# A change to a kernel

A Trainium2 kernel in raw Bass. Each change is traced through the code before it is run; then its result is given, and at the end why.

## The inputs

From the reference program:

~~~python
kernel_name = 'mk_macaron_d1_jaxref_r8_ad4abf'
_drawn_inputs = setup_inputs
def setup_inputs(seed: int=0):
    np.random.seed(seed)
    _w = jnp.asarray
    def _L0_attn_setup():
        import jax, jax.numpy as jnp
        import numpy as np
        B, N, D = (4, 512, 128)
        EPS = 1e-05
        key = jax.random.key(seed)
        kx, kq, kk, kv, ka, kg, ko = jax.random.split(key, 7)
        s = D ** (-0.5)
        return {'x': jax.random.normal(kx, (B, N, D), dtype=jnp.float32), 'gamma': jnp.ones((D,), dtype=jnp.float32), 'wq': jax.random.normal(kq, (D, D), dtype=jnp.float32) * s, 'wk': jax.random.normal(kk, (D, D), dtype=jnp.float32) * s, 'wv': jax.random.normal(kv, (D, D), dtype=jnp.float32) * s, 'wa': jax.random.normal(ka, (D, 2 * D), dtype=jnp.float32) * s, 'wg': jax.random.normal(kg, (D, D), dtype=jnp.float32) * s, 'wo': jax.random.normal(ko, (D, D), dtype=jnp.float32) * s}
    _L0_attn_in = _L0_attn_setup()
    def _L0_ffn_setup():
        import jax, jax.numpy as jnp
        import numpy as np
        B, S, D, E, H = (2, 128, 128, 16, 256)
        TOP_K = 2
        TEMP = 1.0
        key = jax.random.key(seed)
        ks = jax.random.split(key, 4)
        sc_d = 1.0 / np.sqrt(D)
        sc_h = 1.0 / np.sqrt(H)
        return {'x': jax.random.normal(ks[0], (B, S, D), dtype=jnp.float32), 'Wr': jax.random.normal(ks[1], (D, E), dtype=jnp.float32) * sc_d, 'br': jnp.zeros((E,), dtype=jnp.float32), 'W1': jax.random.normal(ks[2], (E, D, H), dtype=jnp.float32) * sc_d, 'b1': jnp.zeros((E, H), dtype=jnp.float32), 'W2': jax.random.normal(ks[3], (E, H, D), dtype=jnp.float32) * sc_h, 'b2': jnp.zeros((E, D), dtype=jnp.float32)}
    _L0_ffn_in = _L0_ffn_setup()
    _d = {'L0_attn_x': _L0_attn_in['x'], 'L0_attn_gamma': _L0_attn_in['gamma'], 'L0_attn_wq': _L0_attn_in['wq'], 'L0_attn_wk': _L0_attn_in['wk'], 'L0_attn_wv': _L0_attn_in['wv'], 'L0_attn_wa': _L0_attn_in['wa'], 'L0_attn_wg': _L0_attn_in['wg'], 'L0_attn_wo': _L0_attn_in['wo'], 'L0_ffn_Wr': _L0_ffn_in['Wr'], 'L0_ffn_br': _L0_ffn_in['br'], 'L0_ffn_W1': _L0_ffn_in['W1'], 'L0_ffn_b1': _L0_ffn_in['b1'], 'L0_ffn_W2': _L0_ffn_in['W2'], 'L0_ffn_b2': _L0_ffn_in['b2']}
    _x0 = _d['L0_attn_x']
    _d['L0_attn_x'] = jax.random.normal(jax.random.fold_in(jax.random.key(seed), 1), (32, 256, 128), dtype=_x0.dtype)
    del _x0
    return _d
def setup_inputs(seed=0):
    import zlib
    import numpy as np
    out = dict(_drawn_inputs(seed))
    spreads = {'L0_attn_gamma': (1.0, 0.2),
     'L0_ffn_br': (0.0, 0.1),
     'L0_ffn_b1': (0.0, 0.1),
     'L0_ffn_b2': (0.0, 0.1)}
    factors = {}
    for name, (base, spread) in spreads.items():
        noise = np.random.default_rng([zlib.crc32(name.encode()), seed]).standard_normal(out[name].shape)
        drawn = base * np.exp(spread * noise) if base else spread * noise
        out[name] = jnp.asarray(drawn.astype(out[name].dtype))
    for name, factor in factors.items():
        out[name] = (out[name] * factor).astype(out[name].dtype)
    return out
~~~

## The kernel

This version passes the check below. Parts that the changes do not touch are left out, as marked.

~~~python
import concourse.bass as bass
from concourse import mybir
from contextlib import ExitStack
P = 128
D = 128
B, N = 32, 256
E, H = 16, 256
G = 4
T = B * N // G // P
C = N // T
BG = B // G
NT = 2 * T + E
NP = NT // 2
SLOTS = 4
EPS = 1e-5
TINY = 1e-18
ORDER = [("R", 0, 0), ("R", 0, 1), ("E", 0, 0), ("R", 0, 2), ("C", 0, 0), ("A", 0), ("E", 0, 1), ("A2", 0),
         ("A3", 0), ("R", 1, 0), ("R", 0, 3), ("C", 0, 1), ("A", 1), ("E", 1, 0), ("A2", 1), ("A3", 1), ("R", 1, 1),
         ("E", 0, 2), ("C", 1, 0), ("C", 0, 2), ("A", 2), ("E", 1, 1), ("A2", 2), ("A3", 2), ("R", 1, 2),
         ("E", 0, 3), ("C", 1, 1), ("C", 0, 3), ("A", 3), ("E", 1, 2), ("A2", 3), ("A3", 3), ("R", 1, 3),
         ("C", 1, 2), ("E", 1, 3), ("C", 1, 3)]
def build(nc, x, gamma, wq, wk, wv, wa, wg, wo, wr, br, w1, b1, w2, b2, out):
    f32, bf16, i32, u32 = mybir.dt.float32, mybir.dt.bfloat16, mybir.dt.int32, mybir.dt.uint32
    ALU = mybir.AluOpType
    ACT = mybir.ActivationFunctionType
    AX = mybir.AxisListType
    ds = bass.ds
    add, sub, mult = ALU.add, ALU.subtract, ALU.mult
    x_v = x.rearrange("(g b) (c l) d -> g (b c) l d", g=G, l=T)
    out_v = out.rearrange("(g b) (c l) d -> g (b c) l d", g=G, l=T)
    rows_in = [nc.dram_tensor(f"rows_in{g}", (NT * P, D), f32, kind="Internal").ap() for g in range(G)]
    rows_out = [nc.dram_tensor(f"rows_out{g}", (NT * P, D), f32, kind="Internal").ap() for g in range(G)]
    bias1_parts = nc.dram_tensor("bias1_parts", (3, E, H), bf16, kind="Internal").ap()
    bias2_parts = nc.dram_tensor("bias2_parts", (3, E, D), bf16, kind="Internal").ap()
    kind_no = {}
    psum_before = {}
    seen, last = {}, None
    for st in ORDER:
        kind_no[st] = seen.get(st[0], 0)
# ... lines 40 to 43 left out
    with ExitStack() as ctx:
        def sb(name, shape, dt):
            return ctx.enter_context(nc.sbuf_tensor(name, shape, dt))
        def sem(name):
            return ctx.enter_context(nc.semaphore(name))
        X = sb("X", [P, G, T, D], f32)
        XL = sb("XL", [P, 2, T, D], f32)
        W1 = sb("W1", [P, E * H], f32)
        W2 = sb("W2", [P, E * H], f32)
        B1R = sb("B1R", [3, E * H], bf16)
        B2R = sb("B2R", [3, E * D], bf16)
        WA = sb("WA", [P, 6, D], f32)
        WO = sb("WO", [P, D], f32)
        WR = sb("WR", [P, E], f32)
        BR = sb("BR", [P, E], f32)
        GM = sb("GM", [P, 1], f32)
        GS = sb("GS", [P, 1], f32)
        ident = sb("ident", [P, P], f32)
        onesf = sb("onesf", [P, P], f32)
        before = sb("before", [P, P], bf16)
        ones = sb("ones", [P, P], bf16)
        iota_i = sb("iota_i", [P, NT], i32)
        iota_f = sb("iota_f", [P, NT], f32)
        keep = sb("keep", [P, E, T + 1], f32)
        IDX = sb("IDX", [P, G, T, 2], u32)
        WGT = sb("WGT", [P, G, 2, T], f32)
        TE = sb("TE", [1, G, NT], i32)
        stats = sb("stats", [P, T, 6], f32)
        m2 = sb("m2", [P, T], f32)
        df = sb("df", [P, T], f32)
# ... lines 74 to 79 left out
        XT = sb("XT", [P, T * D], f32)
        LG = sb("LG", [P, T, E], f32)
        MX = sb("MX", [P, T, 8], f32)
        IX = sb("IX", [P, T, 8], u32)
        IXF = sb("IXF", [P, T, 2], f32)
# ... lines 85 to 95 left out
        tef = sb("tef", [1, NT], f32)
        xs = sb("xs", [P, SLOTS, 2, D], f32)
        xsT = sb("xsT", [P, 2, 2 * P], f32)
        hid = sb("hid", [P, 2, 2 * H], f32)
        hidT = sb("hidT", [P, 2, 4 * P], f32)
        eo = sb("eo", [P, SLOTS, 2, D], f32)
        got = sb("got", [P, SLOTS, 2, D], f32)
        kv = sb("kv", [P, T * P], f32)
        cr = sb("cr", [P, T, P], f32)
        ci = sb("ci", [P, T, P], f32)
        qg = sb("qg", [P, T * P], f32)
        S = sb("S", [P, T, 4, P], f32)
        scratch = sb("scratch", [P, 1024], f32)
        K = sb("K", [P, 2, BG, C], f32)
        k1 = sb("k1", [P, 2, BG], f32)
        k2 = sb("k2", [P, 2, BG], f32)
        S_flat = S[:].rearrange("p l f c -> p (l f c)")
        W = T * P
        tmp = [S_flat[:, i * W:(i + 1) * W] for i in range(4)]
        XN = kv[:].rearrange("p (l d) -> p l d", l=T)
        zeros = kv[:]
        b1f, b2f = S_flat[0:E, 0:H], S_flat[0:E, H:H + D]
        b1r, b2r = S_flat[0:E, 512:512 + H], S_flat[0:E, 512 + H:512 + H + D]
        b1p = S_flat[0:E, 1024:2048].bitcast(bf16)[:, 0:3 * H].rearrange("e (k h) -> e k h", k=3)
        b2p = S_flat[0:E, 2048:3072].bitcast(bf16)[:, 0:3 * D].rearrange("e (k h) -> e k h", k=3)
        hot = scratch[:, 0:512].rearrange("p (k t e) -> p k t e", k=2, t=T)
        sel = scratch[:, 512:1024].rearrange("p (k t e) -> p k t e", k=2, t=T)
        tcmp = scratch[0:1, 0:NT * E].rearrange("p (t e) -> p t e", t=NT)
        t1 = scratch[:, 0:512].rearrange("p (a r c) -> p a r c", a=2, r=2)
        t2 = scratch[:, 512:1024].rearrange("p (a r c) -> p a r c", a=2, r=2)
        ps = [ctx.enter_context(nc.psum_tensor(f"bank{i}", [P, 512], f32)) for i in range(8)]
        x_in = [sem(f"x_in{g}") for g in range(G)]
        zeroed = [sem(f"zeroed{g}") for g in range(G)]
        w_in, ew_in, bias_in, parts_out, bias_rows = sem("w_in"), sem("ew_in"), sem("bias_in"), sem("parts_out"), sem("bias_rows")
        consts, zero_ready, parts_ready = sem("consts"), sem("zero_ready"), sem("parts_ready")
        dve_chain, pool_chain = sem("dve_chain"), sem("pool_chain")
        rank_read, x_added, gs_ready = sem("rank_read"), sem("x_added"), sem("gs_ready")
        xl_ready, xt_ps, xt_sb, logits_ps = sem("xl_ready"), sem("xt_ps"), sem("xt_sb"), sem("logits_ps")
        gap_ready, gap_exp, mask_ready, rank_ps, rows_ready = (sem("gap_ready"), sem("gap_exp"), sem("mask_ready"),
                                                             sem("rank_ps"), sem("rows_ready"))
        scattered = [sem(f"scattered{i}") for i in range(2)]
        xs_in = [sem(f"xs_in{i}") for i in range(SLOTS)]
        eo_out = [sem(f"eo_out{i}") for i in range(SLOTS)]
        xsT_ps, xsT_sb, hid_ps, hid_sb = sem("xsT_ps"), sem("xsT_sb"), sem("hid_ps"), sem("hid_sb")
        hidT_ps, hidT_sb, eo_ps, eo_sb = sem("hidT_ps"), sem("hidT_sb"), sem("eo_ps"), sem("eo_sb")
        got_in = [sem(f"got_in{i}") for i in range(SLOTS)]
        combined = sem("combined")
        xn_ready, xnT_ps, xnT_sb = sem("xn_ready"), sem("xnT_ps"), sem("xnT_sb")
        proj_ps, proj_act, proj_dve = sem("proj_ps"), sem("proj_act"), sem("proj_dve")
        r2_ready, r_ready, m_ready, sg_ready = sem("r2_ready"), sem("r_ready"), sem("m_ready"), sem("sg_ready")
        y_ready, wo_ps, stored = sem("y_ready"), sem("wo_ps"), sem("stored")
        block = ctx.enter_context(nc.Block())
        small_weights, expert_weights = 9 * 16, 3 * 16
        @block.sync
        def _(sp):
            sp.dma_start(X[:, 0, :, :], x_v[0]).then_inc(x_in[0], 16)
            sp.dma_start(b1f, b1).then_inc(bias_in, 16)
            sp.dma_start(b2f, b2).then_inc(bias_in, 16)
            sp.dma_start(WR[:], wr).then_inc(w_in, 16)
            sp.dma_start(BR[:], br.partition_broadcast(P)).then_inc(w_in, 16)
            sp.dma_start(GM[:], gamma.rearrange("(d o) -> d o", o=1)).then_inc(w_in, 16)
            for i, w in enumerate((wq, wg, wk, wv)):
                sp.dma_start(WA[:, i, :], w).then_inc(w_in, 16)
            sp.dma_start(WA[:, 4:6, :], wa.rearrange("d (a c) -> d a c", a=2)).then_inc(w_in, 16)
            sp.dma_start(WO[:], wo).then_inc(w_in, 16)
            sp.dma_start(X[:, 1, :, :], x_v[1]).then_inc(x_in[1], 16)
            sp.wait_ge(zero_ready, 1)
            for g in range(G):
                half = NT * P * D // (P * T * D)
                for i in range(half):
                    sp.dma_start(rows_in[g][i * P * T:(i + 1) * P * T, :].rearrange("(p t) d -> p (t d)", p=P),
                                 zeros).then_inc(zeroed[g], 16)
                if g == 0:
                    sp.dma_start(W1[:].rearrange("d (e h) -> d e h", e=E), w1.rearrange("e d h -> d e h")).then_inc(ew_in, 16)
                    sp.dma_start(W2[:].rearrange("h (e c o) -> h e c o", e=E, c=2)[:, :, 0, :],
                                 w2.rearrange("e (c h) o -> c h e o", c=2)[0]).then_inc(ew_in, 16)
                    sp.dma_start(W2[:].rearrange("h (e c o) -> h e c o", e=E, c=2)[:, :, 1, :],
                                 w2.rearrange("e (c h) o -> c h e o", c=2)[1]).then_inc(ew_in, 16)
                    sp.wait_ge(parts_ready, 1)
                    sp.dma_start(bias1_parts.rearrange("k e h -> e k h"), b1p).then_inc(parts_out, 16)
                    sp.dma_start(bias2_parts.rearrange("k e h -> e k h"), b2p).then_inc(parts_out, 16)
                    sp.wait_ge(parts_out, 32)
                    sp.dma_start(B1R[:], bias1_parts.rearrange("k e h -> k (e h)")).then_inc(bias_rows, 16)
                    sp.dma_start(B2R[:], bias2_parts.rearrange("k e h -> k (e h)")).then_inc(bias_rows, 16)
                if g + 2 < G:
                    sp.dma_start(X[:, g + 2, :, :], x_v[g + 2]).then_inc(x_in[g + 2], 16)
            def pair_rows(t, i):
                return t[ds(i * 2 * P, 2 * P), :].rearrange("(q p) d -> p q d", p=P)
            def experts(n, f, g):
                def load(i, q, u, waits=True):
                    if waits:
                        sp.wait_ge(xsT_ps, n * NP + i - SLOTS + 1)
                    sp.dma_start(xs[:, u, :, :], pair_rows(rows_in[g], i)).then_inc(xs_in[u], 16)
                def store(i):
                    sp.wait_ge(eo_sb, n * NP + i + 1)
                def put(i, u):
                    store(i)
                    sp.dma_start(pair_rows(rows_out[g], i), eo[:, u, :, :]).then_inc(eo_out[u], 16)
                rn = kind_no[("R", f, g)]
                sp.wait_ge(scattered[rn % 2], 16 * 2 * T * (rn // 2 + 1))
                for i in range(8):
                    load(i, i // SLOTS, i % SLOTS, n > 0 or i >= SLOTS)
                    if i >= 6:
                        put(i - 6, (i - 6) % SLOTS)
                with sp.Fori(2, NP // SLOTS) as q:
                    for u in range(SLOTS):
                        load(q * SLOTS + u, q, u)
                        put(q * SLOTS + (u - 6), (u - 6) % SLOTS)
                for i in range(NP - 6, NP):
                    put(i, i % SLOTS)
            waiting = []
            for st in ORDER:
                if st[0] == "E":
# ... lines 209 to 222 left out
        def _(pool):
            chain = [0]
            def link(ins):
                chain[0] += 1
                ins.then_inc(pool_chain, 1)
                pool.wait_ge(pool_chain, chain[0])
# ... lines 229 to 240 left out
            def scatter(n, f, g):
                pool.wait_ge(rows_ready, n + 1)
                pool.wait_ge(zeroed[g], 16 * (NT // T))
                for j in range(T):
                    for k in range(2):
                        pool.indirect_dma_start(rows_in[g], bass.IndirectOffsetOnAxis(IDX[:, g, j, k:k + 1], 0),
                                                XL[:, n % 2, j, :], None).then_inc(scattered[n % 2], 16)
            def gather(n, en, f, g):
                for u in range(SLOTS):
                    pool.wait_ge(eo_out[u], 16 * (NP // SLOTS) * (en + 1))
                for j in range(T):
                    u = j % SLOTS
                    if n * T + j >= SLOTS:
                        pool.wait_ge(combined, n * T + j - SLOTS + 1)
                    for k in range(2):
                        pool.indirect_dma_start(got[:, u, k, :], None, rows_out[g],
                                                bass.IndirectOffsetOnAxis(IDX[:, g, j, k:k + 1], 0)).then_inc(got_in[u], 16)
            for st in ORDER:
                if st[0] == "R":
# ... lines 260 to 263 left out
        def _(act):
            def route(n, f, g):
                for i in range(4):
                    act.wait_ge(xt_ps, 4 * n + i + 1)
                    act.activation(XT[:, i * 512:(i + 1) * 512], ps[i][:], ACT.Copy).then_inc(xt_sb, 1)
                act.wait_ge(gap_ready, n + 1)
                act.activation(gexp[:], gap[:], ACT.Exp).then_inc(gap_exp, 1)
            def experts(n):
                at = n * NP
                def gelu(m, v):
                    act.wait_ge(hid_ps, at + m + 1)
                    act.activation(hid[:, v, :], ps[2 + v][:], ACT.Gelu).then_inc(hid_sb, 1)
                def move_hidT(m, v):
                    act.wait_ge(hidT_ps, at + m + 1)
                    act.activation(hidT[:, v, :], ps[4 + v][:], ACT.Copy).then_inc(hidT_sb, 1)
                def move_eo(m, u, q=None):
                    act.wait_ge(eo_ps, at + m + 1)
                    if q is not None:
                        act.wait_ge(eo_out[u], 16 * (n * (NP // SLOTS) + q))
                    ins = act.activation(eo[:, u, :, :].rearrange("p a b -> p (a b)"), ps[6 + u % 2][:, 0:256], ACT.Copy)
                    ins.then_inc(eo_sb, 1)
                    return ins
                def move_xsT(m, v):
                    act.wait_ge(xsT_ps, at + m + 1)
                    act.activation(xsT[:, v, :], ps[v][:, 0:256], ACT.Copy).then_inc(xsT_sb, 1)
                def step(m, u, q, static):
                    if not static or m < NP:
                        gelu(m, u % 2)
                    if not static or 1 <= m <= NP:
                        move_hidT(m - 1, (u - 1) % 2)
                    if not static or m >= 2:
                        late = q + (u - 2) // SLOTS
                        move_eo(m - 2, (u - 2) % SLOTS, late if not static or late + n > 0 else None)
                    if not static or m + 2 < NP:
                        move_xsT(m + 2, u % 2)
                move_xsT(0, 0)
                move_xsT(1, 1)
                for m in range(2 * SLOTS):
                    step(m, m % SLOTS, m // SLOTS, True)
                with act.Fori(2, NP // SLOTS - 1) as q:
                    for u in range(SLOTS):
                        step(q * SLOTS + u, u, q, False)
                for m in range(NP - SLOTS, NP + 2):
                    step(m, m % SLOTS, m // SLOTS, True)
            def attention(n, g):
                for i in range(4):
                    act.wait_ge(xnT_ps, 4 * n + i + 1)
                    act.activation(XT[:, i * 512:(i + 1) * 512], ps[i][:], ACT.Copy, scale=GS[:, 0:1]).then_inc(xnT_sb, 1)
                for blk in range(4):
                    cols = slice(blk * 512, (blk + 1) * 512)
                    steps = slice(blk * 4, blk * 4 + 4)
                    def bank(w):
                        return ps[(4 + blk * 6 + w) % 8]
                    def there(w):
                        act.wait_ge(proj_ps, 24 * n + 6 * blk + w + 1)
                    there(0)
                    act.activation(qg[:, cols], bank(0)[:], ACT.Copy).then_inc(proj_act, 1)
                    there(1)
                    act.activation(tmp[3][:, cols], bank(1)[:], ACT.Copy).then_inc(proj_act, 1)
                    there(2)
                    act.activation(kv[:, cols], bank(2)[:], ACT.Copy).then_inc(proj_act, 1)
                    there(4)
                    act.activation(cr[:, steps, :].rearrange("p a b -> p (a b)"), bank(4)[:], ACT.Copy)
                    act.activation(tmp[0][:, cols], bank(4)[:], ACT.Square).then_inc(proj_act, 1)
                    there(5)
                    act.activation(ci[:, steps, :].rearrange("p a b -> p (a b)"), bank(5)[:], ACT.Copy)
                    act.activation(tmp[1][:, cols], bank(5)[:], ACT.Square).then_inc(proj_act, 1)
                act.wait_ge(r2_ready, n + 1)
                act.activation(tmp[2], tmp[0], ACT.Sqrt).then_inc(r_ready, 1)
                act.wait_ge(r_ready, n + 1)
                act.activation(tmp[1], tmp[2], ACT.Sigmoid).then_inc(m_ready, 1)
                act.activation(XT[:], tmp[3], ACT.Silu).then_inc(sg_ready, 1)
# ... lines 336 to 346 left out
        def _(pe):
            def free_banks(st):
                old = psum_before[st]
                if old is None:
                    return
                done = kind_no[old] + 1
                if old[0] == "R":
                    pe.wait_ge(rank_read, done)
                if old[0] == "E":
                    pe.wait_ge(eo_sb, NP * done)
                if old[0] == "A":
                    pe.wait_ge(proj_act, 20 * done)
                    pe.wait_ge(proj_dve, 4 * done)
                if old[0] == "A3":
                    pe.wait_ge(x_added, 4 * done)
# ... lines 362 to 381 left out
            def experts(st, n, f, g):
                at = n * NP
                free_banks(st)
                pe.wait_ge(rows_ready, kind_no[("R", f, g)] + 1)
                if n == 0:
                    pe.wait_ge(bias_rows, 32)
                    pe.wait_ge(ew_in, expert_weights)
                def expert(m, q):
                    return pe.value_load(TE[0:1, g, ds(2 * m + q, 1)], min_val=0, max_val=E - 1)
                def turn_x(m, u, q):
                    pe.wait_ge(xs_in[u], 16 * (n * (NP // SLOTS) + q + 1))
                    for a in range(2):
                        ins = pe.transpose(ps[u % 2][:, a * P:(a + 1) * P], xs[:, u, a, :], ident[:])
                    ins.then_inc(xsT_ps, 1)
                def up(m, v):
                    pair = [expert(m, a) for a in range(2)]
                    pe.wait_ge(xsT_sb, at + m + 1)
                    for a, e in enumerate(pair):
                        o = ps[2 + v][:, a * H:(a + 1) * H]
                        pe.matmul(o, xsT[:, v, a * P:(a + 1) * P], W1[:, ds(e * H, H)], start=True, stop=False)
                        ins = pe.matmul(o, ones[0:3, :], B1R[:, ds(e * H, H)], start=False, stop=True)
                    ins.then_inc(hid_ps, 1)
                def turn_h(m, v):
                    pe.wait_ge(hid_sb, at + m + 1)
                    for a in range(4):
                        ins = pe.transpose(ps[4 + v][:, a * P:(a + 1) * P], hid[:, v, a * P:(a + 1) * P], ident[:])
                    ins.then_inc(hidT_ps, 1)
                def down(m, v, old):
                    pair = [expert(m, a) for a in range(2)]
                    pe.wait_ge(hidT_sb, at + m + 1)
                    if old:
                        pe.wait_ge(eo_sb, at + m - 1)
                    for a, e in enumerate(pair):
                        o = ps[6 + v][:, a * D:(a + 1) * D]
                        for c in range(2):
                            pe.matmul(o, hidT[:, v, (2 * a + c) * P:(2 * a + c + 1) * P],
                                      W2[:, ds(e * H + c * D, D)], start=(c == 0), stop=False)
                        ins = pe.matmul(o, ones[0:3, :], B2R[:, ds(e * D, D)], start=False, stop=True)
                    ins.then_inc(eo_ps, 1)
                def step(m, u, q, static):
                    if not static or m < NP:
                        up(m, u % 2)
                    if not static or 1 <= m <= NP:
                        turn_h(m - 1, (u - 1) % 2)
                    if not static or m >= 2:
                        down(m - 2, u % 2, not static or m >= 4)
                    if not static or m + 2 < NP:
                        turn_x(m + 2, (u + 2) % SLOTS, q + (u + 2) // SLOTS)
                turn_x(0, 0, 0)
                turn_x(1, 1, 0)
                for m in range(SLOTS):
                    step(m, m, 0, True)
                with pe.Fori(1, NP // SLOTS - 1) as q:
                    for u in range(SLOTS):
                        step(q * SLOTS + u, u, q, False)
                for m in range(NP - SLOTS, NP + 2):
                    step(m, m % SLOTS, m // SLOTS, True)
            def attention(st, n, g):
                free_banks(st)
                for i in range(4):
                    pe.wait_ge(xn_ready, 4 * n + i + 1)
                    for j in range(4):
                        ins = pe.transpose(ps[i][:, j * P:(j + 1) * P], XN[:, 4 * i + j, :], ident[:])
                    ins.then_inc(xnT_ps, 1)
                for blk in range(4):
                    pe.wait_ge(xnT_sb, 4 * n + blk + 1)
                    for w in range(6):
                        k = blk * 6 + w
                        if 4 + k - 8 >= 0 and k < 8:
                            pe.wait_ge(xnT_sb, 4 * n + min(k - 3, 4))
                        if k >= 8:
                            old = k - 8
                            if old % 6 == 3:
                                pe.wait_ge(proj_dve, 4 * n + old // 6 + 1)
                            else:
                                pe.wait_ge(proj_act, 20 * n + 5 * (old // 6) + [1, 2, 3, 0, 4, 5][old % 6])
                        pe.matmul(ps[(4 + k) % 8][:], WA[:, w, :], XT[:, blk * 512:(blk + 1) * 512],
                                  start=True, stop=True).then_inc(proj_ps, 1)
# ... lines 460 to 477 left out
        def _(dve):
            chain = [0]
            def link(ins, times=1):
                chain[0] += times
                ins.then_inc(dve_chain, 1)
                dve.wait_ge(dve_chain, chain[0])
# ... lines 484 to 515 left out
            def route(n, f, g):
# ... lines 517 to 569 left out
                link(dve.tensor_tensor(tcmp, iota_f[0:1, :].unsqueeze(2).broadcast_to([1, NT, E]),
                                       cum[0:1, :].unsqueeze(1).broadcast_to([1, NT, E]), ALU.is_ge))
                link(dve.tensor_reduce(tef[:].unsqueeze(2), tcmp, AX.X, add))
                dve.tensor_scalar(TE[0:1, g, :], tef[:], float(E - 1), None, ALU.min).then_inc(rows_ready, 1)
            def combine(n, g):
                with dve.Fori(0, T // SLOTS) as q:
                    for u in range(SLOTS):
                        dve.wait_ge(got_in[u], q * 32 + 32 * (n * (T // SLOTS) + 1))
                    for k in range(2):
                        for u in range(SLOTS):
                            j = ds(q * SLOTS + u, 1)
                            xt = X[:, g, j, :].rearrange("p a b -> p (a b)")
                            ins = dve.scalar_tensor_tensor(out=xt, in0=got[:, u, k, :], scalar=WGT[:, g, k, j], in1=xt,
                                                           op0=mult, op1=add)
                            if k == 1:
                                ins.then_inc(combined, 1)
                        if k == 0:
                            ins.then_inc(dve_chain, 1)
                            dve.wait_ge(dve_chain, q + (chain[0] + 1))
                chain[0] += T // SLOTS
                dve.wait_ge(combined, T * (n + 1))
            def attention(n, g):
                if n == 0:
                    for i in range(G):
                        dve.wait_ge(zeroed[i], 16 * (NT // T))
                norm(g, XN, True, xn_ready)
                for blk in range(4):
                    cols = slice(blk * 512, (blk + 1) * 512)
                    dve.wait_ge(proj_act, 20 * n + 5 * blk + 3)
                    dve.wait_ge(proj_ps, 24 * n + 6 * blk + 4)
                    dve.tensor_tensor(kv[:, cols], ps[(4 + blk * 6 + 3) % 8][:], kv[:, cols], mult).then_inc(proj_dve, 1)
                dve.wait_ge(proj_act, 20 * (n + 1))
                crf, cif = cr[:].rearrange("p l c -> p (l c)"), ci[:].rearrange("p l c -> p (l c)")
                dve.scalar_tensor_tensor(out=tmp[0], in0=tmp[0], scalar=TINY * TINY, in1=tmp[1],
                                         op0=add, op1=add).then_inc(r2_ready, 1)
                dve.wait_ge(r_ready, n + 1)
                link(dve.reciprocal(tmp[0], tmp[2]))
                dve.wait_ge(m_ready, n + 1)
                link(dve.tensor_tensor(tmp[0], tmp[0], tmp[1], mult))
                dve.scalar_tensor_tensor(out=crf, in0=crf, scalar=TINY, in1=tmp[0], op0=add, op1=mult)
                dve.tensor_tensor(cif, cif, tmp[0], mult)
                dve.wait_ge(sg_ready, n + 1)
                link(dve.tensor_tensor(qg[:], qg[:], XT[:], mult))
# ... lines 613 to 649 left out
            def add_attention(n, g):
                for i in range(4):
                    dve.wait_ge(wo_ps, 4 * n + i + 1)
                    xq = X[:, g, 4 * i:4 * i + 4, :].rearrange("p t d -> p (t d)")
                    dve.tensor_tensor(xq, ps[i][:], xq, add).then_inc(x_added, 1)
                dve.wait_ge(x_added, 4 * (n + 1))
            dve.wait_ge(bias_in, 32)
            for k in range(3):
                if k < 2:
                    dve.tensor_copy(b1p[:, k, :], b1f)
                link(dve.tensor_copy(b2p[:, k, :], b2f))
                if k < 2:
                    dve.tensor_tensor(b1f, b1f, b1p[:, k, :], sub)
                    link(dve.tensor_tensor(b2f, b2f, b2p[:, k, :], sub))
            dve.tensor_copy(b1p[:, 2, :], b1f).then_inc(parts_ready, 1)
            dve.wait_ge(consts, 1)
            dve.wait_ge(w_in, small_weights)
            for st in ORDER:
                if st[0] == "R":
# ... lines 669 to 677 left out
_INS = ["L0_attn_x", "L0_attn_gamma", "L0_attn_wq", "L0_attn_wk", "L0_attn_wv", "L0_attn_wa", "L0_attn_wg", "L0_attn_wo",
        "L0_ffn_Wr", "L0_ffn_br", "L0_ffn_W1", "L0_ffn_b1", "L0_ffn_W2", "L0_ffn_b2"]
def kernel(**inputs):
# ... lines 681 to 685 left out
    for name in _INS:
        a = np.ascontiguousarray(inputs[name])
        arrays["in_" + name] = a
        args.append(nc.dram_tensor("in_" + name, a.shape, mybir.dt.from_np(a.dtype), kind="ExternalInput").ap())
    args.append(nc.dram_tensor("out_0", (B, N, D), mybir.dt.float32, kind="ExternalOutput").ap())
# ... lines 691 to 693 left out
~~~

## The check

Each version is built for the chip and then run in the instruction-level simulator with its race detector on. The run must end, and the outputs must be finite and agree with the reference within bounds. A version can fail by a data race, a semaphore race, a deadlock, NaN or inf, wrong values, a read of memory that it has not written, or a refusal by the build. The simulator fills memory that was never written with NaN and refuses most reads of bytes that still belong to an earlier tile.

## Change 1, to the kernel above

~~~diff
--- before.py
+++ after.py
@@ -12,13 +12,14 @@
 NT = 2 * T + E
 NP = NT // 2
 SLOTS = 4
+RING = 8
 EPS = 1e-5
 TINY = 1e-18
-ORDER = [("R", 0, 0), ("R", 0, 1), ("E", 0, 0), ("R", 0, 2), ("C", 0, 0), ("A", 0), ("E", 0, 1), ("A2", 0),
-         ("A3", 0), ("R", 1, 0), ("R", 0, 3), ("C", 0, 1), ("A", 1), ("E", 1, 0), ("A2", 1), ("A3", 1), ("R", 1, 1),
-         ("E", 0, 2), ("C", 1, 0), ("C", 0, 2), ("A", 2), ("E", 1, 1), ("A2", 2), ("A3", 2), ("R", 1, 2),
-         ("E", 0, 3), ("C", 1, 1), ("C", 0, 3), ("A", 3), ("E", 1, 2), ("A2", 3), ("A3", 3), ("R", 1, 3),
-         ("C", 1, 2), ("E", 1, 3), ("C", 1, 3)]
+ORDER = [("R", 0, 0), ("R", 0, 1), ("E", 0, 0), ("R", 0, 2), ("E", 0, 1), ("R", 0, 3), ("C", 0, 0), ("A", 0),
+         ("E", 0, 2), ("A2", 0), ("C", 0, 1), ("A3", 0), ("R", 1, 0), ("A", 1), ("E", 0, 3), ("A2", 1), ("C", 0, 2),
+         ("A3", 1), ("R", 1, 1), ("A", 2), ("E", 1, 0), ("A2", 2), ("C", 0, 3), ("A3", 2), ("R", 1, 2), ("A", 3),
+         ("E", 1, 1), ("A2", 3), ("C", 1, 0), ("A3", 3), ("R", 1, 3), ("E", 1, 2), ("C", 1, 1), ("C", 1, 2),
+         ("E", 1, 3), ("C", 1, 3)]
 def build(nc, x, gamma, wq, wk, wv, wa, wg, wo, wr, br, w1, b1, w2, b2, out):
     f32, bf16, i32, u32 = mybir.dt.float32, mybir.dt.bfloat16, mybir.dt.int32, mybir.dt.uint32
     ALU = mybir.AluOpType
@@ -30,7 +31,7 @@
     out_v = out.rearrange("(g b) (c l) d -> g (b c) l d", g=G, l=T)
     rows_in = [nc.dram_tensor(f"rows_in{g}", (NT * P, D), f32, kind="Internal").ap() for g in range(G)]
     rows_out = [nc.dram_tensor(f"rows_out{g}", (NT * P, D), f32, kind="Internal").ap() for g in range(G)]
-    bias1_parts = nc.dram_tensor("bias1_parts", (3, E, H), bf16, kind="Internal").ap()
+    up_weights = nc.dram_tensor("up_weights", (E, D, H + 2), f32, kind="Internal").ap()
     bias2_parts = nc.dram_tensor("bias2_parts", (3, E, D), bf16, kind="Internal").ap()
     kind_no = {}
     psum_before = {}
@@ -48,9 +49,8 @@
             return ctx.enter_context(nc.semaphore(name))
         X = sb("X", [P, G, T, D], f32)
         XL = sb("XL", [P, 2, T, D], f32)
-        W1 = sb("W1", [P, E * H], f32)
+        WUP = sb("WUP", [P, SLOTS, 2, H + 2], f32)
         W2 = sb("W2", [P, E * H], f32)
-        B1R = sb("B1R", [3, E * H], bf16)
         B2R = sb("B2R", [3, E * D], bf16)
         WA = sb("WA", [P, 6, D], f32)
         WO = sb("WO", [P, D], f32)
@@ -67,7 +67,7 @@
         keep = sb("keep", [P, E, T + 1], f32)
         IDX = sb("IDX", [P, G, T, 2], u32)
         WGT = sb("WGT", [P, G, 2, T], f32)
-        TE = sb("TE", [1, G, NT], i32)
+        TE = sb("TE", [1, G, NP], i32)
         stats = sb("stats", [P, T, 6], f32)
         m2 = sb("m2", [P, T], f32)
         df = sb("df", [P, T], f32)
@@ -96,10 +96,9 @@
         tef = sb("tef", [1, NT], f32)
         xs = sb("xs", [P, SLOTS, 2, D], f32)
         xsT = sb("xsT", [P, 2, 2 * P], f32)
-        hid = sb("hid", [P, 2, 2 * H], f32)
         hidT = sb("hidT", [P, 2, 4 * P], f32)
         eo = sb("eo", [P, SLOTS, 2, D], f32)
-        got = sb("got", [P, SLOTS, 2, D], f32)
+        got = sb("got", [P, RING, 2, D], f32)
         kv = sb("kv", [P, T * P], f32)
         cr = sb("cr", [P, T, P], f32)
         ci = sb("ci", [P, T, P], f32)
@@ -114,10 +113,8 @@
         tmp = [S_flat[:, i * W:(i + 1) * W] for i in range(4)]
         XN = kv[:].rearrange("p (l d) -> p l d", l=T)
         zeros = kv[:]
-        b1f, b2f = S_flat[0:E, 0:H], S_flat[0:E, H:H + D]
-        b1r, b2r = S_flat[0:E, 512:512 + H], S_flat[0:E, 512 + H:512 + H + D]
-        b1p = S_flat[0:E, 1024:2048].bitcast(bf16)[:, 0:3 * H].rearrange("e (k h) -> e k h", k=3)
-        b2p = S_flat[0:E, 2048:3072].bitcast(bf16)[:, 0:3 * D].rearrange("e (k h) -> e k h", k=3)
+        b2f = S_flat[0:E, 0:D]
+        b2p = S_flat[0:E, 1024:2048].bitcast(bf16)[:, 0:3 * D].rearrange("e (k h) -> e k h", k=3)
         hot = scratch[:, 0:512].rearrange("p (k t e) -> p k t e", k=2, t=T)
         sel = scratch[:, 512:1024].rearrange("p (k t e) -> p k t e", k=2, t=T)
         tcmp = scratch[0:1, 0:NT * E].rearrange("p (t e) -> p t e", t=NT)
@@ -126,7 +123,8 @@
         ps = [ctx.enter_context(nc.psum_tensor(f"bank{i}", [P, 512], f32)) for i in range(8)]
         x_in = [sem(f"x_in{g}") for g in range(G)]
         zeroed = [sem(f"zeroed{g}") for g in range(G)]
-        w_in, ew_in, bias_in, parts_out, bias_rows = sem("w_in"), sem("ew_in"), sem("bias_in"), sem("parts_out"), sem("bias_rows")
+        w_in, down_in, up_put = sem("w_in"), sem("down_in"), sem("up_put")
+        bias_in, parts_out, bias_rows = sem("bias_in"), sem("parts_out"), sem("bias_rows")
         consts, zero_ready, parts_ready = sem("consts"), sem("zero_ready"), sem("parts_ready")
         dve_chain, pool_chain = sem("dve_chain"), sem("pool_chain")
         rank_read, x_added, gs_ready = sem("rank_read"), sem("x_added"), sem("gs_ready")
@@ -136,20 +134,20 @@
         scattered = [sem(f"scattered{i}") for i in range(2)]
         xs_in = [sem(f"xs_in{i}") for i in range(SLOTS)]
         eo_out = [sem(f"eo_out{i}") for i in range(SLOTS)]
+        up_in = [sem(f"up_in{i}") for i in range(SLOTS)]
         xsT_ps, xsT_sb, hid_ps, hid_sb = sem("xsT_ps"), sem("xsT_sb"), sem("hid_ps"), sem("hid_sb")
-        hidT_ps, hidT_sb, eo_ps, eo_sb = sem("hidT_ps"), sem("hidT_sb"), sem("eo_ps"), sem("eo_sb")
-        got_in = [sem(f"got_in{i}") for i in range(SLOTS)]
+        eo_ps, eo_sb = sem("eo_ps"), sem("eo_sb")
+        got_in = [sem(f"got_in{i}") for i in range(RING)]
         combined = sem("combined")
         xn_ready, xnT_ps, xnT_sb = sem("xn_ready"), sem("xnT_ps"), sem("xnT_sb")
         proj_ps, proj_act, proj_dve = sem("proj_ps"), sem("proj_act"), sem("proj_dve")
         r2_ready, r_ready, m_ready, sg_ready = sem("r2_ready"), sem("r_ready"), sem("m_ready"), sem("sg_ready")
         y_ready, wo_ps, stored = sem("y_ready"), sem("wo_ps"), sem("stored")
         block = ctx.enter_context(nc.Block())
-        small_weights, expert_weights = 9 * 16, 3 * 16
+        small_weights, down_weights, up_parts = 9 * 16, 2 * 16, 3 * 16
         @block.sync
         def _(sp):
             sp.dma_start(X[:, 0, :, :], x_v[0]).then_inc(x_in[0], 16)
-            sp.dma_start(b1f, b1).then_inc(bias_in, 16)
             sp.dma_start(b2f, b2).then_inc(bias_in, 16)
             sp.dma_start(WR[:], wr).then_inc(w_in, 16)
             sp.dma_start(BR[:], br.partition_broadcast(P)).then_inc(w_in, 16)
@@ -158,51 +156,64 @@
                 sp.dma_start(WA[:, i, :], w).then_inc(w_in, 16)
             sp.dma_start(WA[:, 4:6, :], wa.rearrange("d (a c) -> d a c", a=2)).then_inc(w_in, 16)
             sp.dma_start(WO[:], wo).then_inc(w_in, 16)
+            sp.dma_start(up_weights[:, :, 0:H], w1).then_inc(up_put, 16)
+            for c in range(2):
+                sp.dma_start(up_weights[:, :, H + c:H + c + 1],
+                             b1[:, c * P:(c + 1) * P].rearrange("e (p o) -> e p o", o=1)).then_inc(up_put, 16)
             sp.dma_start(X[:, 1, :, :], x_v[1]).then_inc(x_in[1], 16)
             sp.wait_ge(zero_ready, 1)
             for g in range(G):
-                half = NT * P * D // (P * T * D)
-                for i in range(half):
+                for i in range(NT // T):
                     sp.dma_start(rows_in[g][i * P * T:(i + 1) * P * T, :].rearrange("(p t) d -> p (t d)", p=P),
                                  zeros).then_inc(zeroed[g], 16)
                 if g == 0:
-                    sp.dma_start(W1[:].rearrange("d (e h) -> d e h", e=E), w1.rearrange("e d h -> d e h")).then_inc(ew_in, 16)
-                    sp.dma_start(W2[:].rearrange("h (e c o) -> h e c o", e=E, c=2)[:, :, 0, :],
-                                 w2.rearrange("e (c h) o -> c h e o", c=2)[0]).then_inc(ew_in, 16)
-                    sp.dma_start(W2[:].rearrange("h (e c o) -> h e c o", e=E, c=2)[:, :, 1, :],
-                                 w2.rearrange("e (c h) o -> c h e o", c=2)[1]).then_inc(ew_in, 16)
+                    for c in range(2):
+                        sp.dma_start(W2[:].rearrange("h (e c o) -> h e c o", e=E, c=2)[:, :, c, :],
+                                     w2.rearrange("e (c h) o -> c h e o", c=2)[c]).then_inc(down_in, 16)
                     sp.wait_ge(parts_ready, 1)
-                    sp.dma_start(bias1_parts.rearrange("k e h -> e k h"), b1p).then_inc(parts_out, 16)
                     sp.dma_start(bias2_parts.rearrange("k e h -> e k h"), b2p).then_inc(parts_out, 16)
-                    sp.wait_ge(parts_out, 32)
-                    sp.dma_start(B1R[:], bias1_parts.rearrange("k e h -> k (e h)")).then_inc(bias_rows, 16)
+                    sp.wait_ge(parts_out, 16)
                     sp.dma_start(B2R[:], bias2_parts.rearrange("k e h -> k (e h)")).then_inc(bias_rows, 16)
                 if g + 2 < G:
                     sp.dma_start(X[:, g + 2, :, :], x_v[g + 2]).then_inc(x_in[g + 2], 16)
+            sp.wait_ge(up_put, up_parts)
             def pair_rows(t, i):
                 return t[ds(i * 2 * P, 2 * P), :].rearrange("(q p) d -> p q d", p=P)
             def experts(n, f, g):
-                def load(i, q, u, waits=True):
-                    if waits:
+                rn = kind_no[("R", f, g)]
+                def load_rows(i, u, old=True):
+                    if old:
                         sp.wait_ge(xsT_ps, n * NP + i - SLOTS + 1)
                     sp.dma_start(xs[:, u, :, :], pair_rows(rows_in[g], i)).then_inc(xs_in[u], 16)
-                def store(i):
+                def load_weights(i, u, old=True):
+                    both = sp.value_load(TE[0:1, g, ds(i, 1)], min_val=0, max_val=E * E - 1)
+                    if old:
+                        sp.wait_ge(hid_sb, n * NP + i - SLOTS + 1)
+                    for a, e in enumerate((both % E, both // E)):
+                        sp.dma_start(WUP[:, u, a, :], up_weights[ds(e, 1), :, :].rearrange("o d h -> (o d) h")).then_inc(up_in[u], 16)
+                def store(i, u):
                     sp.wait_ge(eo_sb, n * NP + i + 1)
-                def put(i, u):
-                    store(i)
                     sp.dma_start(pair_rows(rows_out[g], i), eo[:, u, :, :]).then_inc(eo_out[u], 16)
-                rn = kind_no[("R", f, g)]
+                sp.wait_ge(rows_ready, rn + 1)
+                load_weights(0, 0, n > 0)
+                load_weights(1, 1, n > 0)
                 sp.wait_ge(scattered[rn % 2], 16 * 2 * T * (rn // 2 + 1))
-                for i in range(8):
-                    load(i, i // SLOTS, i % SLOTS, n > 0 or i >= SLOTS)
-                    if i >= 6:
-                        put(i - 6, (i - 6) % SLOTS)
+                for i in range(SLOTS):
+                    load_rows(i, i, n > 0)
+                load_weights(2, 2, n > 0)
+                load_weights(3, 3, n > 0)
+                def step(i, u, static=False):
+                    if not static or i < NP:
+                        load_rows(i, u)
+                        load_weights(i, u)
+                    store(i - SLOTS, u)
+                for i in range(SLOTS, 2 * SLOTS):
+                    step(i, i % SLOTS)
                 with sp.Fori(2, NP // SLOTS) as q:
                     for u in range(SLOTS):
-                        load(q * SLOTS + u, q, u)
-                        put(q * SLOTS + (u - 6), (u - 6) % SLOTS)
-                for i in range(NP - 6, NP):
-                    put(i, i % SLOTS)
+                        step(q * SLOTS + u, u)
+                for i in range(NP, NP + SLOTS):
+                    step(i, i % SLOTS, True)
             waiting = []
             for st in ORDER:
                 if st[0] == "E":
@@ -249,9 +260,9 @@
                 for u in range(SLOTS):
                     pool.wait_ge(eo_out[u], 16 * (NP // SLOTS) * (en + 1))
                 for j in range(T):
-                    u = j % SLOTS
-                    if n * T + j >= SLOTS:
-                        pool.wait_ge(combined, n * T + j - SLOTS + 1)
+                    u = j % RING
+                    if n * T + j >= RING:
+                        pool.wait_ge(combined, n * T + j - RING + 1)
                     for k in range(2):
                         pool.indirect_dma_start(got[:, u, k, :], None, rows_out[g],
                                                 bass.IndirectOffsetOnAxis(IDX[:, g, j, k:k + 1], 0)).then_inc(got_in[u], 16)
@@ -270,32 +281,29 @@
                 act.activation(gexp[:], gap[:], ACT.Exp).then_inc(gap_exp, 1)
             def experts(n):
                 at = n * NP
-                def gelu(m, v):
+                def gelu(m, v, u):
                     act.wait_ge(hid_ps, at + m + 1)
-                    act.activation(hid[:, v, :], ps[2 + v][:], ACT.Gelu).then_inc(hid_sb, 1)
-                def move_hidT(m, v):
-                    act.wait_ge(hidT_ps, at + m + 1)
-                    act.activation(hidT[:, v, :], ps[4 + v][:], ACT.Copy).then_inc(hidT_sb, 1)
+                    for k in range(4):
+                        ins = act.activation(hidT[:, v, k * P:(k + 1) * P], ps[2 + v][:, k * P:(k + 1) * P], ACT.Gelu,
+                                             bias=WUP[:, u, k // 2, H + k % 2:H + k % 2 + 1])
+                    ins.then_inc(hid_sb, 1)
                 def move_eo(m, u, q=None):
                     act.wait_ge(eo_ps, at + m + 1)
                     if q is not None:
                         act.wait_ge(eo_out[u], 16 * (n * (NP // SLOTS) + q))
-                    ins = act.activation(eo[:, u, :, :].rearrange("p a b -> p (a b)"), ps[6 + u % 2][:, 0:256], ACT.Copy)
-                    ins.then_inc(eo_sb, 1)
-                    return ins
+                    act.activation(eo[:, u, :, :].rearrange("p a b -> p (a b)"), ps[6 + u % 2][:, 0:256],
+                                   ACT.Copy).then_inc(eo_sb, 1)
                 def move_xsT(m, v):
                     act.wait_ge(xsT_ps, at + m + 1)
                     act.activation(xsT[:, v, :], ps[v][:, 0:256], ACT.Copy).then_inc(xsT_sb, 1)
                 def step(m, u, q, static):
                     if not static or m < NP:
-                        gelu(m, u % 2)
-                    if not static or 1 <= m <= NP:
-                        move_hidT(m - 1, (u - 1) % 2)
-                    if not static or m >= 2:
-                        late = q + (u - 2) // SLOTS
-                        move_eo(m - 2, (u - 2) % SLOTS, late if not static or late + n > 0 else None)
+                        gelu(m, u % 2, u)
                     if not static or m + 2 < NP:
                         move_xsT(m + 2, u % 2)
+                    if not static or m >= 1:
+                        late = q + (u - 1) // SLOTS
+                        move_eo(m - 1, (u - 1) % SLOTS, late if not static or late + n > 0 else None)
                 move_xsT(0, 0)
                 move_xsT(1, 1)
                 for m in range(2 * SLOTS):
@@ -303,7 +311,7 @@
                 with act.Fori(2, NP // SLOTS - 1) as q:
                     for u in range(SLOTS):
                         step(q * SLOTS + u, u, q, False)
-                for m in range(NP - SLOTS, NP + 2):
+                for m in range(NP - SLOTS, NP + 1):
                     step(m, m % SLOTS, m // SLOTS, True)
             def attention(n, g):
                 for i in range(4):
@@ -385,30 +393,26 @@
                 pe.wait_ge(rows_ready, kind_no[("R", f, g)] + 1)
                 if n == 0:
                     pe.wait_ge(bias_rows, 32)
-                    pe.wait_ge(ew_in, expert_weights)
-                def expert(m, q):
-                    return pe.value_load(TE[0:1, g, ds(2 * m + q, 1)], min_val=0, max_val=E - 1)
+                    pe.wait_ge(down_in, down_weights)
                 def turn_x(m, u, q):
                     pe.wait_ge(xs_in[u], 16 * (n * (NP // SLOTS) + q + 1))
                     for a in range(2):
                         ins = pe.transpose(ps[u % 2][:, a * P:(a + 1) * P], xs[:, u, a, :], ident[:])
                     ins.then_inc(xsT_ps, 1)
-                def up(m, v):
-                    pair = [expert(m, a) for a in range(2)]
+                def up(m, u, q):
+                    pe.wait_ge(up_in[u], 32 * (n * (NP // SLOTS) + q + 1))
                     pe.wait_ge(xsT_sb, at + m + 1)
-                    for a, e in enumerate(pair):
-                        o = ps[2 + v][:, a * H:(a + 1) * H]
-                        pe.matmul(o, xsT[:, v, a * P:(a + 1) * P], W1[:, ds(e * H, H)], start=True, stop=False)
-                        ins = pe.matmul(o, ones[0:3, :], B1R[:, ds(e * H, H)], start=False, stop=True)
+                    for a in range(2):
+                        for c in range(2):
+                            k = 2 * a + c
+                            ins = pe.matmul(ps[2 + u % 2][:, k * P:(k + 1) * P], WUP[:, u, a, c * P:(c + 1) * P],
+                                            xsT[:, u % 2, a * P:(a + 1) * P], start=True, stop=True)
                     ins.then_inc(hid_ps, 1)
-                def turn_h(m, v):
+                def experts_of(m):
+                    both = pe.value_load(TE[0:1, g, ds(m, 1)], min_val=0, max_val=E * E - 1)
+                    return both % E, both // E
+                def down(m, v, pair, old):
                     pe.wait_ge(hid_sb, at + m + 1)
-                    for a in range(4):
-                        ins = pe.transpose(ps[4 + v][:, a * P:(a + 1) * P], hid[:, v, a * P:(a + 1) * P], ident[:])
-                    ins.then_inc(hidT_ps, 1)
-                def down(m, v, old):
-                    pair = [expert(m, a) for a in range(2)]
-                    pe.wait_ge(hidT_sb, at + m + 1)
                     if old:
                         pe.wait_ge(eo_sb, at + m - 1)
                     for a, e in enumerate(pair):
@@ -419,14 +423,14 @@
                         ins = pe.matmul(o, ones[0:3, :], B2R[:, ds(e * D, D)], start=False, stop=True)
                     ins.then_inc(eo_ps, 1)
                 def step(m, u, q, static):
+                    if not static or m >= 1:
+                        pair = experts_of(m - 1)
                     if not static or m < NP:
-                        up(m, u % 2)
-                    if not static or 1 <= m <= NP:
-                        turn_h(m - 1, (u - 1) % 2)
-                    if not static or m >= 2:
-                        down(m - 2, u % 2, not static or m >= 4)
+                        up(m, u, q)
                     if not static or m + 2 < NP:
                         turn_x(m + 2, (u + 2) % SLOTS, q + (u + 2) // SLOTS)
+                    if not static or m >= 1:
+                        down(m - 1, (u - 1) % 2, pair, not static or m >= 3)
                 turn_x(0, 0, 0)
                 turn_x(1, 1, 0)
                 for m in range(SLOTS):
@@ -434,7 +438,7 @@
                 with pe.Fori(1, NP // SLOTS - 1) as q:
                     for u in range(SLOTS):
                         step(q * SLOTS + u, u, q, False)
-                for m in range(NP - SLOTS, NP + 2):
+                for m in range(NP - SLOTS, NP + 1):
                     step(m, m % SLOTS, m // SLOTS, True)
             def attention(st, n, g):
                 free_banks(st)
@@ -570,23 +574,27 @@
                 link(dve.tensor_tensor(tcmp, iota_f[0:1, :].unsqueeze(2).broadcast_to([1, NT, E]),
                                        cum[0:1, :].unsqueeze(1).broadcast_to([1, NT, E]), ALU.is_ge))
                 link(dve.tensor_reduce(tef[:].unsqueeze(2), tcmp, AX.X, add))
-                dve.tensor_scalar(TE[0:1, g, :], tef[:], float(E - 1), None, ALU.min).then_inc(rows_ready, 1)
+                link(dve.tensor_scalar(tef[:], tef[:], float(E - 1), None, ALU.min))
+                tef2 = tef[:].rearrange("o (i a) -> o i a", a=2)
+                dve.scalar_tensor_tensor(out=TE[0:1, g, :], in0=tef2[:, :, 1], scalar=float(E), in1=tef2[:, :, 0],
+                                         op0=mult, op1=add).then_inc(rows_ready, 1)
             def combine(n, g):
-                with dve.Fori(0, T // SLOTS) as q:
-                    for u in range(SLOTS):
-                        dve.wait_ge(got_in[u], q * 32 + 32 * (n * (T // SLOTS) + 1))
-                    for k in range(2):
-                        for u in range(SLOTS):
-                            j = ds(q * SLOTS + u, 1)
-                            xt = X[:, g, j, :].rearrange("p a b -> p (a b)")
-                            ins = dve.scalar_tensor_tensor(out=xt, in0=got[:, u, k, :], scalar=WGT[:, g, k, j], in1=xt,
-                                                           op0=mult, op1=add)
-                            if k == 1:
-                                ins.then_inc(combined, 1)
-                        if k == 0:
-                            ins.then_inc(dve_chain, 1)
-                            dve.wait_ge(dve_chain, q + (chain[0] + 1))
-                chain[0] += T // SLOTS
+                with dve.Fori(0, T // RING) as q:
+                    for half in range(2):
+                        for u in range(half * 4, half * 4 + 4):
+                            dve.wait_ge(got_in[u], q * 32 + 32 * (n * (T // RING) + 1))
+                        for k in range(2):
+                            for u in range(half * 4, half * 4 + 4):
+                                j = ds(q * RING + u, 1)
+                                xt = X[:, g, j, :].rearrange("p a b -> p (a b)")
+                                ins = dve.scalar_tensor_tensor(out=xt, in0=got[:, u, k, :], scalar=WGT[:, g, k, j], in1=xt,
+                                                               op0=mult, op1=add)
+                                if k == 1:
+                                    ins.then_inc(combined, 1)
+                            if k == 0:
+                                ins.then_inc(dve_chain, 1)
+                                dve.wait_ge(dve_chain, q * 2 + (chain[0] + 1 + half))
+                chain[0] += 2 * (T // RING)
                 dve.wait_ge(combined, T * (n + 1))
             def attention(n, g):
                 if n == 0:
@@ -653,15 +661,11 @@
                     xq = X[:, g, 4 * i:4 * i + 4, :].rearrange("p t d -> p (t d)")
                     dve.tensor_tensor(xq, ps[i][:], xq, add).then_inc(x_added, 1)
                 dve.wait_ge(x_added, 4 * (n + 1))
-            dve.wait_ge(bias_in, 32)
-            for k in range(3):
-                if k < 2:
-                    dve.tensor_copy(b1p[:, k, :], b1f)
+            dve.wait_ge(bias_in, 16)
+            for k in range(2):
                 link(dve.tensor_copy(b2p[:, k, :], b2f))
-                if k < 2:
-                    dve.tensor_tensor(b1f, b1f, b1p[:, k, :], sub)
-                    link(dve.tensor_tensor(b2f, b2f, b2p[:, k, :], sub))
-            dve.tensor_copy(b1p[:, 2, :], b1f).then_inc(parts_ready, 1)
+                link(dve.tensor_tensor(b2f, b2f, b2p[:, k, :], sub))
+            dve.tensor_copy(b2p[:, 2, :], b2f).then_inc(parts_ready, 1)
             dve.wait_ge(consts, 1)
             dve.wait_ge(w_in, small_weights)
             for st in ORDER:
~~~

### Trace

1. The diff, hunk by hunk.
 - Constants: `RING = 8` is new and `ORDER` is rearranged.
 - DRAM: `bias1_parts` goes; `up_weights` (16,128,258) f32 comes.
 - SBUF: `W1`, `B1R` and `hid` go; `WUP` [P,4,2,258] f32 comes; `got` has 8 slots; `TE` holds NP entries.
 - Views: `b1f`, `b1r`, `b1p`, `b2r` go; `b2f` and `b2p` move inside `S_flat`.
 - Semaphores: `ew_in`, `hidT_ps`, `hidT_sb` go; `down_in`, `up_put`, `up_in[4]` come; `got_in` has 8; `bias_in`, `parts_out` and `bias_rows` stay.
 - SP: builds `up_weights`; loads `W2`; fewer bias DMAs; `experts` streams weights by expert number.
 - Pool: `gather` uses 8 slots.
 - ACT: Gelu with a pointer bias writes `hidT` directly from banks 2 and 3.
 - PE: `up` makes the hidden layer already transposed; `turn_h` goes; `down` runs one step later.
 - DVE: `TE` packs two experts; `combine` works in halves; the setup splits only b2.

2. Sizes. T = 32·256/4/128 = 16, NT = 48, NP = 24. `WUP` takes 4·2·258·4 = 8256 bytes per partition, and `got` grows by 4096. `W1` (16384), `B1R` (8192) and `hid` (4096) are removed, so the total shrinks and space is no issue.

3. The DVE setup. `dve.wait_ge(bias_in, 16)` faces one increment of 16, from the `b2f` load. For k = 0, 1 each copy and each subtraction is linked, so `dve_chain` orders every read after its write. The third copy raises `parts_ready`. `b2p` lies in columns 1024 to 2047 of `S_flat`, and its 384 bf16 elements take 192 of those words, apart from `b2f` in 0 to 127. Closed.

4. The SP bias path. `parts_out` receives 16 from the single `bias2_parts` store, and `sp.wait_ge(parts_out, 16)` matches. `B2R` is then loaded with `.then_inc(bias_rows, 16)`. This is under `if g == 0:`, so it is issued once in the kernel. Who consumes `bias_rows`? The PE hunk keeps, as an unchanged context line, `pe.wait_ge(bias_rows, 32)` under `if n == 0:`. Before the change two DMAs, for `B1R` and `B2R`, gave 32. The `B1R` DMA and its increment are deleted, and the remaining DMA gives 16. The Trainium skill's DMA page says a DMA's semaphore has risen by the full 16 when all data has landed, so one DMA with an increment of 16 reaches exactly 16. No other printed line raises `bias_rows`. The wait for 32 cannot be met.

5. What follows from that wait. The PE queue runs `("R",0,0)`, `("R",0,1)`, then `("E",0,0)` with n = 0. It passes `free_banks` and the `rows_ready` wait, then stops at 32 with the semaphore at 16. No `turn_x` is issued, so `xsT_ps` stays 0. ACT in `experts(0)` stands at `act.wait_ge(xsT_ps, 1)`. SP loads rows 0 to 3 and weights 0 to 3, then step(4) waits for `xsT_ps` at 1. Pool cannot pass `rows_ready` in its third scatter. DVE can go no further than work needing PE results. Every queue ends waiting on PE, and PE waits on nothing that can come.

6. Could something fail before PE arrives there? The first two routes come first. The changed end of `route` links the `min` on `tef`, then writes `TE[0:1, g, :]` with 24 values from `tef2` of shape [1,24,2]: odd member times 16 plus even member, at most 255, exact in fp32. The shapes agree. The middle of `route` is left out and unchanged by the diff.

7. The `up_weights` build. Three DMAs write disjoint columns (0 to 255, 256, 257) and each gives 16 to `up_put`; SP waits for 48, which is `up_parts`, before any weight load. The b1 columns are 16·128 = 2048 single elements, far below the 65,535 descriptors per engine. Nothing reads `up_weights` sooner.

8. Weight streaming. `both % E` and `both // E` invert the packing, giving the even and the odd tile. Slot u receives two DMAs of 16, and PE waits for 32·(6n + q + 1): 32 at first, 64 in the next round. A new round is gated by `hid_sb` at i − 3, raised after Gelu of pair i − 4, which follows that pair's matmuls. So only one round per semaphore is in flight.

9. Buffers of the expert pipeline, had it run. `up(m)` rewrites bank 2 + m % 2 after `down(m-2)` waited for `hid_sb` of m − 2. `gelu(m)` rewrites its half of `hidT` after `hid_ps`, which comes after `down(m-2)` on PE; matmuls complete in program order by the TensorE page. The Gelu bias is a [128,1] column of `WUP`, legal for ACTIVATE. `eo` is rewritten after the matching `eo_out`.

10. `got` with 8 slots. At j = 8 Pool waits for `combined` at 1, which frees slot 0. DVE waits for 32 on trip 0 and 64 on trip 1 at n = 0, and the next stage starts at 96. The chain counts run 1, 2, 3, 4 past `chain[0]`, which then grows by 4. These agree.

11. Weighing. The streaming, ring and packing changes hold as traced. The unmatched `pe.wait_ge(bias_rows, 32)` is certain on every schedule and is met at the first expert stage, before any output is stored. The forecast is a hang, with `bias_rows` at 16.

Verdict before the run: it deadlocks (chance of passing: 2 in 100).

### Result

The version was refused by the build.

~~~text
ValueError: Your last dimension for up_weights ap.ap=[[258, 2048]] isn't contiguous! This results in O(n) DMAs for 1 element each. Fix or silence with `dma_start(..., allow_slow_non_contiguous=True)` or `with nc.allow_non_contiguous_dma(reason=...)`, which add [1, 1] padding
  line 695, in kernel: build(nc, *args)
  line 148, in build: @block.sync
  line 161, in _: sp.dma_start(up_weights[:, :, H + c:H + c + 1],
~~~

## Trying a fix

The build refuses the bias part of `up_weights`. A row there is H + 2 = 258 elements, so `up_weights[:, :, H + c:H + c + 1]` is E·D = 2048 single elements at step 258, the message's `[[258, 2048]]`. Change 1's `for c in range(2)` store set it off. A repair needs both bias columns written as adjacent pairs. Swapping dims in the DMA would give the `b1` source a last step of 128, so the swap belongs on chip: load 32 contiguous rows, transpose on PE, copy, store pairs. Placing it in the first expert stage, before `turn_x`, uses its existing bank wait and `ident` after routing. Silencing the check is no cure. Step 4's separate fault also stands: `bias_rows` reaches 16 while PE waits for 32.

~~~diff
--- before.py
+++ after.py
@@ -53,4 +53,6 @@
         W2 = sb("W2", [P, E * H], f32)
         B2R = sb("B2R", [3, E * D], bf16)
+        b1c = sb("b1c", [2 * E, P], f32)
+        b1t = sb("b1t", [P, 2 * E], f32)
         WA = sb("WA", [P, 6, D], f32)
         WO = sb("WO", [P, D], f32)
@@ -126,4 +128,5 @@
         w_in, down_in, up_put = sem("w_in"), sem("down_in"), sem("up_put")
         bias_in, parts_out, bias_rows = sem("bias_in"), sem("parts_out"), sem("bias_rows")
+        b1_in, b1_ps, b1_ready = sem("b1_in"), sem("b1_ps"), sem("b1_ready")
         consts, zero_ready, parts_ready = sem("consts"), sem("zero_ready"), sem("parts_ready")
         dve_chain, pool_chain = sem("dve_chain"), sem("pool_chain")
@@ -145,5 +148,5 @@
         y_ready, wo_ps, stored = sem("y_ready"), sem("wo_ps"), sem("stored")
         block = ctx.enter_context(nc.Block())
-        small_weights, down_weights, up_parts = 9 * 16, 2 * 16, 3 * 16
+        small_weights, down_weights, up_parts = 9 * 16, 2 * 16, 2 * 16
         @block.sync
         def _(sp):
@@ -158,7 +161,5 @@
             sp.dma_start(WO[:], wo).then_inc(w_in, 16)
             sp.dma_start(up_weights[:, :, 0:H], w1).then_inc(up_put, 16)
-            for c in range(2):
-                sp.dma_start(up_weights[:, :, H + c:H + c + 1],
-                             b1[:, c * P:(c + 1) * P].rearrange("e (p o) -> e p o", o=1)).then_inc(up_put, 16)
+            sp.dma_start(b1c[:], b1.rearrange("e (c p) -> (e c) p", c=2)).then_inc(b1_in, 16)
             sp.dma_start(X[:, 1, :, :], x_v[1]).then_inc(x_in[1], 16)
             sp.wait_ge(zero_ready, 1)
@@ -177,4 +178,8 @@
                 if g + 2 < G:
                     sp.dma_start(X[:, g + 2, :, :], x_v[g + 2]).then_inc(x_in[g + 2], 16)
+            sp.wait_ge(up_put, 16)
+            sp.wait_ge(b1_ready, 1)
+            sp.dma_start(up_weights[:, :, H:H + 2].rearrange("e d c -> d e c"),
+                         b1t[:].rearrange("p (e c) -> p e c", c=2)).then_inc(up_put, 16)
             sp.wait_ge(up_put, up_parts)
             def pair_rows(t, i):
@@ -305,4 +310,7 @@
                         late = q + (u - 1) // SLOTS
                         move_eo(m - 1, (u - 1) % SLOTS, late if not static or late + n > 0 else None)
+                if n == 0:
+                    act.wait_ge(b1_ps, 1)
+                    act.activation(b1t[:], ps[0][:, 0:2 * E], ACT.Copy).then_inc(b1_ready, 1)
                 move_xsT(0, 0)
                 move_xsT(1, 1)
@@ -393,5 +401,8 @@
                 pe.wait_ge(rows_ready, kind_no[("R", f, g)] + 1)
                 if n == 0:
-                    pe.wait_ge(bias_rows, 32)
+                    pe.wait_ge(b1_in, 16)
+                    pe.transpose(ps[0][:, 0:2 * E], b1c[:], ident[0:2 * E, 0:2 * E]).then_inc(b1_ps, 1)
+                    pe.wait_ge(b1_ready, 1)
+                    pe.wait_ge(bias_rows, 16)
                     pe.wait_ge(down_in, down_weights)
                 def turn_x(m, u, q):
~~~

Both sides of the bias store now end in a contiguous pair, and column 2e + c of `b1t` holds half c of expert e. `up_put` counts two DMAs, 32; `bias_rows` meets its wait at 16. The new SBUF tensors take 640 bytes per partition at most, less than was freed. SP waits for ACT only after issuing every load that routing needs, so no cycle appears. The untested register arithmetic `both % E` and `both // E`, and left-out lines, remain the main risks. Chance of passing: 66 in 100.

The patched version passed the check.

The passing run confirms the paired bias store, the register arithmetic and, with the other hunks, `bias_rows` at 16; no hunk ran alone, nor did the version run on a chip. The patch cures the refusal and keeps the pointer bias. SP now issues its first loads of rows into `xs` and of expert weights into `WUP` only after `b1_ready`. "A repair needs both bias columns written as adjacent pairs" is too strong: another layout could serve. "Silencing the check is no cure" is too strong as well: the message offers that way, and it gives the pattern as a cost, not as wrong data. Its bank and `ident` ordering rested on left-out lines.

## Why change 1 failed

The rule that decides the case is the message's: in raw Bass, a `dma_start` whose access pattern, once folded, ends in a strided dimension is refused while the block is traced, because it moves one element at a time, unless the code allows it in one of the ways that the message names. The Trainium skill's DMA page gives the same pattern as a cost, one descriptor per element. Before the change, b1 went through `bias1_parts` in whole rows, so no store ended in a step. The second rule: a wait must not ask for more than its increments add up to; the deleted `B1R` load had supplied the other half of `bias_rows`.

The trace in hindsight. Step 7 missed the fault. It reached the very lines, counted the single elements, and compared them only with the limit of 65,535 descriptors per engine. It took for granted that the builder accepts any pattern under that limit. The slice has width 1 in a row of `H + 2`, so its stride could be read off the declaration of `up_weights`. The passing kernel's `rearrange("(d o) -> d o", o=1)` load of `GM` reads contiguous DRAM, so it was no precedent.

Step 11 forecast a hang at the first expert stage, though a refusal while tracing precedes any run. Read against the old code, step 1's "`down` runs one step later" is reversed: step m now issues `down(m - 1)` where it issued `down(m - 2)`, one step earlier; the verdict does not rest on it.

Steps 4 and 5 found a second fault, the unmatched wait on `bias_rows`. The hang itself was not run, but the patched version lowers that wait to 16 and passes, which agrees with the count.

To carry over. When a change in raw Bass adds a DMA into a narrow column of a wider DRAM row, write out the folded [step, count] list of both sides: if a last step is above 1, expect this builder to refuse the DMA unless the code allows such a pattern, even when the descriptors are far below the limit per engine. Where the cost matters, rearrange the data so that each run is contiguous.
